# A change to a kernel

A Trainium2 kernel in Tile for eight cores. Each change is traced through the code before it is run; then its result is given, and at the end why.

## The inputs

From the reference program:

~~~python
kernel_name = 'mk_seq_preln_d1_jaxref_r8_865fb7'
~~~

The reference program's inputs, by name, type and shape, before any split over the cores:

~~~text
L0_attn_hidden_states: bfloat16 [8, 256, 256]
L0_attn_wq: bfloat16 [2048, 256]
L0_attn_wk: bfloat16 [512, 256]
L0_attn_wv: bfloat16 [512, 256]
L0_attn_wo: bfloat16 [256, 2048]
L0_attn_wq_s: bfloat16 [2048, 256]
L0_attn_wk_s: bfloat16 [512, 256]
L0_attn_wv_s: bfloat16 [512, 256]
L0_attn_wo_s: bfloat16 [256, 2048]
L0_ffn_gate_kernel: bfloat16 [256, 8]
L0_ffn_w0_kernel: bfloat16 [8, 256, 512]
L0_ffn_w1_kernel: bfloat16 [8, 256, 512]
L0_ffn_wo_kernel: bfloat16 [8, 512, 256]
~~~

## The kernel

This version passes the check below.

~~~python
import numpy as np
import ml_dtypes
from concourse import bass, mybir
from concourse.libnrt import PhysicalAddress, get_dma_mask_from_physical, logical_to_physical_core_id
F32 = mybir.dt.float32
BF = mybir.dt.bfloat16
AF = mybir.ActivationFunctionType
ALU = mybir.AluOpType
MESH = ("core_a", "core_b", "hbm")
def input_shard_spec():
    return {"L0_attn_hidden_states": (MESH, None, None)}
def _consts():
    inv = 1.0 / 500000.0 ** (np.arange(0, 64, 2, dtype=np.float64) / 64)
    ang = np.arange(256, dtype=np.float64)[None, :] * inv[:, None]
    cos = np.tile(np.cos(ang), (4, 1))
    sin = np.tile(np.sin(ang), (4, 1))
    mask = np.where(np.arange(128)[:, None] > np.arange(128)[None, :], -1e30, 0.0)
    return np.concatenate([cos, cos, -sin, sin, np.eye(128), mask, mask, mask, mask], axis=1).astype(ml_dtypes.bfloat16)
def _address(arm, rank):
    logical = arm.logical - arm.logical % 8 + rank
    return PhysicalAddress.from_phys(logical_to_physical_core_id(logical, arm.node_id_4) % 128, node_id=arm.node_id_4)
def kernel(tc, ins, outs):
    nc = tc.nc
    x_d = ins["L0_attn_hidden_states"]
    out_d = outs[0]
    cst_d = nc.inline_tensor(_consts(), name="rope_ident")
    groups = [list(range(8))]
    from contextlib import ExitStack
    with ExitStack() as ctx:
        cp = ctx.enter_context(tc.sbuf_pool(name="cp", bufs=1))
        wp = ctx.enter_context(tc.sbuf_pool(name="wp", bufs=1))
        sm = ctx.enter_context(tc.sbuf_pool(name="sm", bufs=2))
        x_sb = cp.tile([128, 2, 256], BF, name="x_sb")
        nc.sync.dma_start(out=x_sb[:], in_=x_d[0].rearrange("(q p) c -> p q c", p=128))
        idt = cp.tile([128, 640], BF, name="idt")
        nc.scalar.dma_start(out=idt[:], in_=cst_d[:, 1024:1664])
        ident = idt[:, 0:128]
        cst = cp.tile([128, 1024], BF, name="cst")
        coscos = cst[:, 0:512].rearrange("p (a b) -> p a b", a=2)
        sinsin = cst[:, 512:1024].rearrange("p (a b) -> p a b", a=2)
        nc.scalar.preload_act_table(AF.Exp)
        wk_n = wp.tile([128, 4, 256], BF, name="wk_n")
        wq_n = [wp.tile([128, 4, 256], BF, name=f"wq_n{b}") for b in range(2)]
        wq_v = ins["L0_attn_wq"][:, :].rearrange("(n b p) c -> n p b c", p=128, n=4)
        nc.scalar.dma_start(out=wk_n[:], in_=ins["L0_attn_wk"][:, :].rearrange("(b p) c -> p b c", p=128))
        for b in range(2):
            nc.scalar.dma_start(out=wq_n[b][:], in_=wq_v[b])
        nc.scalar.dma_start(out=cst[:], in_=cst_d[:, 0:1024])
        wq_p = wp.tile([128, 2048], BF, name="wq_p")
        wq_g = ins["L0_attn_wq"][1024:2048, :].rearrange("(i jh d) c -> i d jh c", i=4, d=32)
        for i in range(4):
            nc.sync.dma_start(out=wq_p[32 * i:32 * i + 32, :].rearrange("p (a c) -> p a c", c=256), in_=wq_g[i])
        wqT = wp.tile([128, 2, 1024], BF, name="wqT")
        wqT1 = wp.tile([128, 16, 128], BF, name="wqT1")
        wvT = wp.tile([128, 2, 512], BF, name="wvT")
        woT = wp.tile([128, 16, 256], BF, name="woT")
        nc.sync.dma_start_transpose(out=wvT[:], in_=ins["L0_attn_wv"][:, :])
        nc.sync.dma_start_transpose(out=wqT1[:], in_=wq_p[:])
        nc.sync.dma_start_transpose(out=woT[:], in_=ins["L0_attn_wo"][:, :])
        gk = cp.tile([128, 2, 8], BF, name="gk")
        nc.sync.dma_start(out=gk[:], in_=ins["L0_ffn_gate_kernel"][:, :].rearrange("(k p) e -> p k e", p=128))
        w0, w1, wo = [], [], []
        for e in range(8):
            for lst, nm, k in ((w0, "w0", 2), (w1, "w1", 2), (wo, "wo", 4)):
                t = wp.tile([128, k, 1024 // k], BF, name=f"{nm}_{e}")
                nc.sync.dma_start(out=t[:], in_=ins[f"L0_ffn_{nm}_kernel"][e].rearrange("(k p) m -> p k m", p=128))
                lst.append(t)
        nhalf = cp.tile([128, 1], F32, name="nhalf")
        nc.gpsimd.memset(nhalf[:], -0.5)
        v_sb = cp.tile([128, 2, 8, 65], BF, name="v_sb")
        nc.gpsimd.memset(v_sb[:, :, :, 64:65], 1.0)
        def stats(src, q):
            st = sm.tile([128, 6], F32, name="st", tag="st", bufs=4)
            mv = sm.tile([128, 2], F32, name="mv", tag="mv", bufs=4)
            rs = sm.tile([128, 1], F32, name="rs", tag="rs", bufs=4)
            nc.vector.bn_stats(out=st[:], in_=src[:, q, :])
            nc.vector.bn_aggr(out=mv[:], in_=st[:])
            nc.vector.tensor_scalar(out=rs[:], in0=mv[:, 1:2], scalar1=1e-5, scalar2=None, op0=ALU.add)
            nc.gpsimd.tensor_tensor(out=rs[:], in0=rs[:], in1=nhalf[:], op=ALU.pow)
            return mv, rs
        def scale(dst, src, q, mv, rs):
            return nc.vector.tensor_scalar(out=dst[:, q, :], in0=src[:, q, :], scalar1=mv[:, 0:1], scalar2=rs[:, 0:1],
                                           op0=ALU.subtract, op1=ALU.mult)
        xn = cp.tile([128, 2, 256], BF, name="xn")
        for q in range(2):
            xn_ins = scale(xn, x_sb, q, *stats(x_sb, q))
        xnT = cp.tile([128, 2, 256], BF, name="xnT")
        wkT = wp.tile([128, 2, 1024 // 2], BF, name="wkT")
        kR = cp.tile([128, 2, 2, 256], BF, name="kR")
        qR = cp.tile([128, 8, 2, 256], BF, name="qR")
        o_sb = cp.tile([128, 2, 2048], BF, name="o_sb")
        oT = cp.tile([128, 2, 16, 128], BF, name="oT")
        x1 = cp.tile([128, 2, 256], F32, name="x1")
        rl_all = cp.tile([128, 16, 4, 1], F32, name="rl_all")
        ones = cp.tile([128, 1], BF, name="ones")
        nc.vector.memset(ones[:], 1.0)
        with tc.psum_pool(name="psA", bufs=2, reuse_waits="tile") as ps, tc.manual_schedule(engines={mybir.EngineType.PE, mybir.EngineType.Pool}):
            def mtile(dt, shape):
                return ps.tile(shape, dt, name="m", tag="m", bufs=4)
            def w_transpose(src):
                m = mtile(BF, [128, 2, 512])
                for cc in range(2):
                    for b in range(4):
                        nc.tensor.transpose(m[:, cc, b * 128:(b + 1) * 128], src[:, b, cc * 128:(cc + 1) * 128], ident)
                return m
            def x_transpose():
                m = mtile(BF, [128, 2, 256])
                for q in range(2):
                    for cc in range(2):
                        nc.tensor.transpose(m[:, cc, q * 128:(q + 1) * 128], xn[:, q, cc * 128:(cc + 1) * 128], ident)
                nc.vector.tensor_copy(out=xnT[:], in_=m[:])
            rope_n = [0]
            def rope(m, dst):
                raw = sm.tile([128, 2, 256], BF, name="raw", tag="raw", bufs=4)
                t1 = sm.tile([128, 2, 256], BF, name="t1", tag="t1", bufs=4)
                t2 = sm.tile([128, 2, 256], BF, name="t2", tag="t2", bufs=4)
                nc.scalar.copy(out=raw[:], in_=m[:])
                nc.vector.tensor_tensor(out=t1[:], in0=raw[:], in1=coscos, op=ALU.mult)
                nc.vector.tensor_tensor(out=t2[:], in0=raw[:, ::-1, :], in1=sinsin, op=ALU.mult)
                rope_n[0] += 1
                eng = nc.gpsimd if 4 <= rope_n[0] <= 8 else nc.vector
                eng.tensor_tensor(out=dst, in0=t1[:], in1=t2[:], op=ALU.add)
            def proj(stat):
                m = mtile(F32, [128, 2, 256])
                for h in range(2):
                    for cc in range(2):
                        nc.tensor.matmul(m[:, h, :], lhsT=stat(h, cc), rhs=xnT[:, cc, :],
                                         start=cc == 0, stop=cc == 1)
                return m
            def wk_block():
                m = w_transpose(wk_n)
                for cc in range(2):
                    for G in range(2):
                        nc.scalar.copy(
                            out=wkT[:, cc, G * 256:(G + 1) * 256].rearrange("p (h i d) -> p i h d", h=2, i=4),
                            in_=m[:, cc, G * 256:(G + 1) * 256].rearrange("p (i h d) -> p i h d", i=4, h=2))
            def wq_block(b):
                m = w_transpose(wq_n[b])
                for cc in range(2):
                    dst = wqT[:, cc, :].rearrange("p (jh i d) -> p i jh d", jh=8, i=4)[:, 2 * b:2 * b + 2]
                    src = m[:, cc, :].rearrange("p (i jh d) -> p i jh d", i=2, jh=8)
                    if cc == 0:
                        nc.scalar.copy(out=dst, in_=src)
                    else:
                        nc.vector.tensor_copy(out=dst, in_=src)
            def q_tile(t):
                def stat(h, cc):
                    if t < 4:
                        c0 = t * 256 + h * 128
                        return wqT[:, cc, c0:c0 + 128]
                    return wqT1[:, (t - 4) * 4 + h * 2 + cc, :]
                rope(proj(stat), qR[:, t])
            def k_tile(G):
                rope(proj(lambda h, cc: wkT[:, cc, G * 256 + h * 128:G * 256 + h * 128 + 128]), kR[:, G])
            def v_proj(kt):
                m = mtile(F32, [128, 512])
                for cc in range(2):
                    nc.tensor.matmul(m[:], lhsT=xnT[:, cc, kt * 128:(kt + 1) * 128], rhs=wvT[:, cc, :],
                                     start=cc == 0, stop=cc == 1)
                nc.scalar.copy(out=v_sb[:, kt, :, 0:64], in_=m[:].rearrange("p (g d) -> p g d", g=8))
            def scores(u):
                G, cols = u
                n = len(cols) * 128
                P = sm.tile([128, 4, 512], BF, name="P", tag="P", bufs=3)
                sp = [ps.tile([128, 2, 512], F32, name="s", tag="s", bufs=2) for _ in range(2)]
                c = 0
                while c < len(cols):
                    t, qt, kt = cols[c]
                    w = 2 if cols[c + 1:c + 2] == [(t, qt + 1, kt)] else 1
                    for h in range(2):
                        for i in range(4):
                            r = slice(32 * i, 32 * i + 32)
                            nc.tensor.matmul(sp[i // 2][:, i % 2, c * 128:(c + w) * 128],
                                             lhsT=kR[r, G, h, kt * 128:(kt + 1) * 128],
                                             rhs=qR[r, t, h, qt * 128:(qt + w) * 128],
                                             start=h == 0 and c == 0, stop=False)
                    c += w
                diag = [c for c, (t, qt, kt) in enumerate(cols) if qt == kt]
                runs = [(0, 4)] if len(diag) == 4 else [(c, 1) for c in diag]
                for i in range(4):
                    for c, w in runs:
                        nc.tensor.matmul(sp[i // 2][:, i % 2, c * 128:(c + w) * 128], lhsT=ident,
                                         rhs=idt[:, 128:128 + w * 128], start=False, stop=c == runs[-1][0])
                for pr in range(2):
                    last_exp[0] = nc.scalar.activation(out=P[:, 2 * pr:2 * pr + 2, 0:n], in_=sp[pr][:, :, 0:n],
                                                       func=AF.Exp, scale=0.125)
                return u, P
            def attend(uP):
                (G, cols), P = uP
                for t, qt in sorted({(t, qt) for t, qt, kt in cols}):
                    o = mtile(F32, [128, 4, 65])
                    for i in range(4):
                        for kt in range(qt + 1):
                            c = cols.index((t, qt, kt)) * 128
                            nc.tensor.matmul(o[:, i, :], lhsT=P[:, i, c:c + 128], rhs=v_sb[:, kt, 4 * G + i, :],
                                             start=kt == 0, stop=kt == qt)
                    rl = rl_all[:, t * 2 + qt]
                    nc.vector.reciprocal(out=rl, in_=o[:, :, 64:65])
                    nc.vector.tensor_tensor(out=o_sb[:, qt, :].rearrange("p (g j d) -> p j g d", g=8, j=4)[:, t % 4, 4 * G:4 * G + 4, :],
                                            in0=o[:, :, 0:64], in1=rl.broadcast_to([128, 4, 64]), op=ALU.mult)
            def chunks(G, jp):
                return [(4 * G + i) * 2 + jp for i in range(4)]
            def o_transpose(G, pairs, dve=False):
                m = mtile(BF, [128, 8, 128])
                for x, (jp, qt) in enumerate(pairs):
                    for k, n in enumerate(chunks(G, jp)):
                        nc.tensor.transpose(m[:, x * 4 + k, :], o_sb[:, qt, n * 128:(n + 1) * 128], ident)
                for x, (jp, qt) in enumerate(pairs):
                    dst = oT[:, qt].rearrange("p (g jp) k -> p jp g k", jp=2)[:, jp, 4 * G:4 * G + 4, :]
                    (nc.scalar.copy if x and not dve else nc.vector.tensor_copy)(out=dst, in_=m[:, x * 4:x * 4 + 4])
            def out_proj(qt):
                m = mtile(F32, [128, 256])
                for n in range(16):
                    nc.tensor.matmul(m[:], lhsT=oT[:, qt, n, :], rhs=woT[:, n, :], start=n == 0, stop=n == 15)
                nc.vector.tensor_tensor(out=x1[:, qt, :], in0=m[:], in1=x_sb[:, qt, :], op=ALU.add)
            def pre_moe(q):
                mv, rs = stats(x1, q)
                scale(xh, x1, q, mv, rs)
                scale(xf, x1, q, mv, rs)
                nc.vector.tensor_tensor(out=xl[:, q, :], in0=xf[:, q, :], in1=xh[:, q, :], op=ALU.subtract)
            def x_tr(q, lo=False):
                src, dst = (xl, xlT) if lo else (xh, xhT)
                m = mtile(BF, [128, 2, 128])
                for cc in range(2):
                    nc.tensor.transpose(m[:, cc, :], src[:, q, cc * 128:(cc + 1) * 128], ident)
                nc.vector.tensor_copy(out=dst[:, q], in_=m[:])
            def gate(q):
                m = mtile(F32, [128, 8])
                for n in range(4):
                    nc.tensor.matmul(m[:], lhsT=(xhT, xlT)[n // 2][:, q, n % 2, :], rhs=gk[:, n % 2, :], start=n == 0, stop=n == 3)
                lg = sm.tile([128, 8], F32, name="lg")
                nc.vector.tensor_copy(out=lg[:], in_=m[:])
                top = sm.tile([128, 8], F32, name="top")
                th = sm.tile([128, 2], F32, name="th")
                c1 = sm.tile([128, 8], F32, name="c1")
                nc.vector.max(out=top[:], in_=lg[:])
                nc.vector.tensor_tensor(out=th[:, 0:1], in0=top[:, 0:1], in1=top[:, 1:2], op=ALU.subtract)
                nc.scalar.activation(out=th[:, 0:1], in_=th[:, 0:1], func=AF.Tanh, scale=0.5)
                nc.vector.tensor_scalar(out=th[:, 1:2], in0=th[:, 0:1], scalar1=-0.5, scalar2=0.5, op0=ALU.mult, op1=ALU.add)
                nc.vector.tensor_scalar(out=c1[:], in0=lg[:], scalar1=top[:, 0:1], scalar2=th[:, 0:1],
                                        op0=ALU.is_equal, op1=ALU.mult)
                nc.vector.tensor_scalar(out=comb[:, q, :], in0=lg[:], scalar1=top[:, 1:2], scalar2=th[:, 1:2],
                                        op0=ALU.is_ge, op1=ALU.mult)
                nc.vector.tensor_tensor(out=comb[:, q, :], in0=comb[:, q, :], in1=c1[:], op=ALU.add)
            def up(q, e):
                h = ps.tile([128, 2, 512], F32, name="h", tag="s", bufs=2)
                for n, w_ in enumerate((w0, w1)):
                    for mc in range(4):
                        for cc in range(2):
                            nc.tensor.matmul(h[:, n, mc * 128:(mc + 1) * 128], lhsT=w_[e][:, cc, mc * 128:(mc + 1) * 128],
                                             rhs=xhT[:, q, cc, :], start=cc == 0, stop=cc == 1)
                sl = sm.tile([128, 512], BF, name="sl", tag="sl", bufs=3)
                it = sm.tile([128, 4, 128], BF, name="it", tag="it", bufs=5)
                nc.scalar.activation(out=sl[:], in_=h[:, 0, :], func=AF.Silu)
                nc.vector.tensor_tensor(out=it[:].rearrange("p a b -> p (a b)"), in0=h[:, 1, :], in1=sl[:], op=ALU.mult)
                return q, e, it
            def down(q, e, it):
                y = mtile(F32, [128, 256])
                for k in range(4):
                    nc.tensor.matmul(y[:], lhsT=it[:, k, :], rhs=wo[e][:, k, :], start=k == 0, stop=k == 3)
                nc.vector.scalar_tensor_tensor(out=(ob if e == 7 else x1)[:, q, :], in0=y[:], scalar=comb[:, q, e:e + 1],
                                               in1=x1[:, q, :], op0=ALU.mult, op1=ALU.add)
            def unsafe_rows():
                lim = sm.tile([128, 2], F32, name="lim")
                bad = sm.tile([128, 2], BF, name="bad")
                cnt = sm.tile([1, 2], mybir.dt.int32, name="cnt")
                flat = rl_all[:].rearrange("p a b c -> p (a b c)")
                nc.vector.tensor_reduce(out=lim[:, 0:1], in_=flat, axis=mybir.AxisListType.X, op=ALU.min)
                nc.vector.tensor_reduce(out=lim[:, 1:2], in_=flat, axis=mybir.AxisListType.X, op=ALU.max)
                nc.vector.tensor_scalar(out=bad[:, 0:1], in0=lim[:, 0:1], scalar1=1e-30, scalar2=None, op0=ALU.is_lt)
                nc.vector.tensor_scalar(out=bad[:, 1:2], in0=lim[:, 1:2], scalar1=1e30, scalar2=None, op0=ALU.is_gt)
                m = mtile(F32, [1, 2])
                nc.tensor.matmul(m[:], lhsT=ones[:], rhs=bad[:], start=True, stop=True)
                nc.vector.tensor_scalar(out=cnt[:, 0:1], in0=m[:, 0:1], scalar1=m[:, 1:2], scalar2=None, op0=ALU.add)
                return cnt
            def safe_attention():
                for t in range(8):
                    G = t // 4
                    for i in range(4):
                        r = slice(32 * i, 32 * i + 32)
                        c0 = ((4 * G + i) * 4 + t % 4) * 64
                        for qt in range(2):
                            nk = (qt + 1) * 128
                            S = mtile(F32, [128, 256])
                            for h in range(2):
                                nc.tensor.matmul(S[:, 0:nk], lhsT=qR[r, t, h, qt * 128:(qt + 1) * 128], rhs=kR[r, G, h, 0:nk],
                                                 start=h == 0, stop=False)
                            nc.tensor.matmul(S[:, qt * 128:nk], lhsT=idt[:, 128:256], rhs=ident, start=False, stop=True)
                            mx = sm.tile([128, 2], F32, name="mx")
                            nc.vector.tensor_reduce(out=mx[:, 0:1], in_=S[:, 0:nk], axis=mybir.AxisListType.X, op=ALU.max)
                            nc.vector.tensor_scalar(out=mx[:, 1:2], in0=mx[:, 0:1], scalar1=-0.125, scalar2=None, op0=ALU.mult)
                            Ps = sm.tile([128, 2, 128], BF, name="Ps")
                            nc.scalar.activation(out=Ps[:, 0:qt + 1, :].rearrange("p a b -> p (a b)"), in_=S[:, 0:nk], func=AF.Exp,
                                                 bias=mx[:, 1:2], scale=0.125)
                            pm = mtile(BF, [128, 2, 128])
                            pT = sm.tile([128, 2, 128], BF, name="pT")
                            for kt in range(qt + 1):
                                nc.tensor.transpose(pm[:, kt, :], Ps[:, kt, :], ident)
                            nc.vector.tensor_copy(out=pT[:, 0:qt + 1, :], in_=pm[:, 0:qt + 1, :])
                            o = mtile(F32, [128, 65])
                            for kt in range(qt + 1):
                                nc.tensor.matmul(o[:], lhsT=pT[:, kt, :], rhs=v_sb[:, kt, 4 * G + i, :], start=kt == 0, stop=kt == qt)
                            nc.vector.reciprocal(out=mx[:, 0:1], in_=o[:, 64:65])
                            nc.vector.tensor_scalar(out=o_sb[:, qt, c0:c0 + 64], in0=o[:, 0:64], scalar1=mx[:, 0:1], scalar2=None,
                                                    op0=ALU.mult)
                for qt in range(2):
                    for G in range(2):
                        o_transpose(G, [(0, qt), (1, qt)])
                    out_proj(qt)
                    pre_moe(qt)
                    x_tr(qt)
                    x_tr(qt, True)
                    gate(qt)
                    for e in range(8):
                        down(*up(qt, e))
            last_exp = [None]
            U = [(0, [(t, 0, 0), (t, 1, 0), (t, 1, 1)]) for t in range(4)]
            U.append((1, [(t, 0, 0) for t in range(4, 8)]))
            U += [(1, [(t, 1, kt) for t in (a, a + 1) for kt in range(2)]) for a in (4, 6)]
            xh = cp.tile([128, 2, 256], BF, name="xh")
            xf = cp.tile([128, 2, 256], F32, name="xf")
            xl = cp.tile([128, 2, 256], BF, name="xl")
            xhT = cp.tile([128, 2, 2, 128], BF, name="xhT")
            xlT = cp.tile([128, 2, 2, 128], BF, name="xlT")
            comb = cp.tile([128, 2, 8], F32, name="comb")
            ob = cp.tile([128, 2, 256], BF, name="ob")
            every = [cp.tile([128, 7, 256], BF, name=f"every{q}") for q in range(2)]
            junk = cp.tile([128, 512], BF, name="junk")
            nc.vector.memset(junk[:], 0.0)
            jp = ps.tile([128, 2, 512], F32, name="jp", tag="s", bufs=2)
            for n in range(9):
                nc.tensor.matmul(jp[:, n % 2, :], lhsT=junk[:, 0:128], rhs=junk[:], start=True, stop=True)
            with tc.issue_after(xn_ins.ins):
                wk_block()
            x_transpose()
            wq_block(0)
            wq_block(1)
            k_tile(0)
            q_tile(0)
            q_tile(1)
            v_proj(0)
            v_proj(1)
            q_tile(2)
            p0 = scores(U[0])
            q_tile(3)
            p1 = scores(U[1])
            attend(p0)
            k_tile(1)
            q_tile(4)
            p2 = scores(U[2])
            attend(p1)
            q_tile(5)
            q_tile(6)
            q_tile(7)
            p3 = scores(U[3])
            attend(p2)
            o_transpose(0, [(0, 0), (0, 1)])
            p4 = scores(U[4])
            attend(p3)
            p5 = scores(U[5])
            o_transpose(0, [(1, 0), (1, 1)])
            attend(p4)
            p6 = scores(U[6])
            o_transpose(1, [(0, 0), (1, 0)], True)
            attend(p5)
            out_proj(0)
            pre_moe(0)
            with tc.issue_after(last_exp[0].ins):
                nc.scalar.preload_act_table(AF.Silu)
                attend(p6)
                x_tr(0)
                pend = [up(0, 0)]
                o_transpose(1, [(0, 1), (1, 1)])
                x_tr(0, True)
                pend.append(up(0, 1))
                out_proj(1)
                pre_moe(1)
                pend.append(up(0, 2))
                gate(0)
                down(*pend[0])
                cnt = unsafe_rows()
                order = [(0, e) for e in range(8)] + [(1, e) for e in range(8)]
                for n in range(3, 16):
                    pend.append(up(*order[n]))
                    down(*pend[n - 2])
                    if n == 5:
                        x_tr(1)
                    if n == 6:
                        x_tr(1, True)
                    if n == 8:
                        gate(1)
                    if n == 10:
                        with tc.high_priority():
                            E = mybir.EngineType
                            n_unsafe = nc.values_load(cnt[0:1, 0:1], engines=[E.PE, E.Activation, E.DVE, E.Pool],
                                                      min_val=0, max_val=256)
                down(*pend[14])
                down(*pend[15])
                with tc.If(n_unsafe > 0, preferred_fallthrough_block=False):
                    safe_attention()
            with tc.collective(replica_groups=groups, shared_outs=[h[:] for h in every], sems=2) as cc:
                for arm in tc.SwitchCoreId([mybir.EngineType.Pool, mybir.EngineType.SP], n=128):
                    rank = arm.logical % 8
                    root = _address(arm, 0)
                    if rank:
                        for q in range(2):
                            cc.remote_dma(every[q][:, rank - 1, :], ob[:, q, :], remote_sem=cc.sems[q], pid=root.pnc,
                                          routing_id=root.rid, dma_engine_mask=get_dma_mask_from_physical(arm.pa.phys, root.phys))
                    else:
                        nc.sync.dma_start(out=out_d[0].rearrange("(q p) d -> p q d", p=128), in_=ob[:])
                        cc.wait_entry_barrier(synchronizes=[h[:] for h in every])
                        total = sum(get_dma_mask_from_physical(_address(arm, r).phys, arm.pa.phys).bit_count() for r in range(1, 8))
                        for q in range(2):
                            cc.wait_inc(cc.sems[q], total, acquire=[every[q][:]])
                            nc.sync.dma_start(out=out_d[1:8, q * 128:(q + 1) * 128, :].rearrange("r p d -> p r d"), in_=every[q][:])
~~~

## The check

Each version is built for the chip and then run in the instruction-level simulator with its race detector on. The run must end, and the outputs must be finite and agree with the reference within bounds. A version can fail by a data race, a semaphore race, a deadlock, NaN or inf, wrong values, a read of memory that it has not written, or a refusal by the build. The simulator fills memory that was never written with NaN and refuses most reads of bytes that still belong to an earlier tile. Tile gives a tile its slot at its first write; tiles of one tag take their slots in the order in which the code first writes them, while other ready work may be reordered; a deadlock over slots is found when the kernel is built. The race detector takes semaphore waits and drains, with what follows from them, as order. Queue order serves between TensorE's matmuls and transposes, except in the row-tile case below; on another engine it does not order a compute instruction's write after an earlier compute instruction's read, whatever the distance. It also counts as data races, when nothing orders them, two engines on one PSUM bank and 32-partition quadrant, reads included; two matmuls from different row tiles of one tiling mode into one bank and quadrant; and two Pool instructions in which different Q7 cores both read or both write the same 16 partitions, the cores being counted from each operand's start partition. A wait on an engine's compute instruction covers its earlier compute instructions. Most reads of SBUF or PSUM bytes last written under another tensor's name are refused, padding included.

## Change 1, to the kernel above

~~~diff
--- before.py
+++ after.py
@@ -7,6 +7,9 @@
 AF = mybir.ActivationFunctionType
 ALU = mybir.AluOpType
 MESH = ("core_a", "core_b", "hbm")
+SLOTS = 64
+DENSE = 2
+NS = 8 - DENSE
 def input_shard_spec():
     return {"L0_attn_hidden_states": (MESH, None, None)}
 def _consts():
@@ -15,7 +18,9 @@
     cos = np.tile(np.cos(ang), (4, 1))
     sin = np.tile(np.sin(ang), (4, 1))
     mask = np.where(np.arange(128)[:, None] > np.arange(128)[None, :], -1e30, 0.0)
-    return np.concatenate([cos, cos, -sin, sin, np.eye(128), mask, mask, mask, mask], axis=1).astype(ml_dtypes.bfloat16)
+    tri = np.triu(np.ones((128, 128)))
+    slot = np.tile(np.arange(1, SLOTS + 1, dtype=np.float64), (128, 1))
+    return np.concatenate([cos, cos, -sin, sin, np.eye(128), mask, mask, mask, mask, tri, slot], axis=1).astype(ml_dtypes.bfloat16)
 def _address(arm, rank):
     logical = arm.logical - arm.logical % 8 + rank
     return PhysicalAddress.from_phys(logical_to_physical_core_id(logical, arm.node_id_4) % 128, node_id=arm.node_id_4)
@@ -59,6 +64,8 @@
         nc.sync.dma_start_transpose(out=woT[:], in_=ins["L0_attn_wo"][:, :])
         gk = cp.tile([128, 2, 8], BF, name="gk")
         nc.sync.dma_start(out=gk[:], in_=ins["L0_ffn_gate_kernel"][:, :].rearrange("(k p) e -> p k e", p=128))
+        dsp = cp.tile([128, 128 + SLOTS], BF, name="dsp")
+        nc.sync.dma_start(out=dsp[:], in_=cst_d[:, 1664:1792 + SLOTS])
         w0, w1, wo = [], [], []
         for e in range(8):
             for lst, nm, k in ((w0, "w0", 2), (w1, "w1", 2), (wo, "wo", 4)):
@@ -96,7 +103,7 @@
         nc.vector.memset(ones[:], 1.0)
         with tc.psum_pool(name="psA", bufs=2, reuse_waits="tile") as ps, tc.manual_schedule(engines={mybir.EngineType.PE, mybir.EngineType.Pool}):
             def mtile(dt, shape):
-                return ps.tile(shape, dt, name="m", tag="m", bufs=4)
+                return ps.tile(shape, dt, name="m", tag="m", bufs=3)
             def w_transpose(src):
                 m = mtile(BF, [128, 2, 512])
                 for cc in range(2):
@@ -224,7 +231,7 @@
                 for cc in range(2):
                     nc.tensor.transpose(m[:, cc, :], src[:, q, cc * 128:(cc + 1) * 128], ident)
                 nc.vector.tensor_copy(out=dst[:, q], in_=m[:])
-            def gate(q):
+            def gate(q, gather=True):
                 m = mtile(F32, [128, 8])
                 for n in range(4):
                     nc.tensor.matmul(m[:], lhsT=(xhT, xlT)[n // 2][:, q, n % 2, :], rhs=gk[:, n % 2, :], start=n == 0, stop=n == 3)
@@ -242,36 +249,87 @@
                 nc.vector.tensor_scalar(out=comb[:, q, :], in0=lg[:], scalar1=top[:, 1:2], scalar2=th[:, 1:2],
                                         op0=ALU.is_ge, op1=ALU.mult)
                 nc.vector.tensor_tensor(out=comb[:, q, :], in0=comb[:, q, :], in1=c1[:], op=ALU.add)
+                if gather:
+                    nc.vector.tensor_scalar(out=sel[:, q, :], in0=lg[:], scalar1=top[:, 1:2], scalar2=None, op0=ALU.is_ge)
+            def pairs(v, q):
+                v = v.rearrange("p (a b) -> p a b", b=2)
+                return v[:, :, ::-1] if q else v
+            def place(q):
+                m = mtile(F32, [128, 8])
+                nc.tensor.matmul(m[:], lhsT=dsp[:, 0:128], rhs=sel[:, q, :], start=True, stop=True)
+                nc.vector.tensor_tensor(out=pos[:, q, :], in0=m[:], in1=sel[:, q, :], op=ALU.mult)
+                nc.vector.tensor_tensor(
+                    out=Pm[:, q].rearrange("p (a b) k -> p a b k", b=2),
+                    in0=dsp[:, 128:128 + SLOTS].unsqueeze(1).unsqueeze(1).broadcast_to([128, NS // 2, 2, SLOTS]),
+                    in1=pairs(pos[:, q, DENSE:8], q).unsqueeze(3).broadcast_to([128, NS // 2, 2, SLOTS]), op=ALU.is_equal)
+                nc.gpsimd.tensor_tensor(
+                    out=Wm[:, q].rearrange("p (a b) k -> p a b k", b=2),
+                    in0=Pm[:, q].rearrange("p (a b) k -> p a b k", b=2),
+                    in1=pairs(comb[:, q, DENSE:8], q).unsqueeze(3).broadcast_to([128, NS // 2, 2, SLOTS]), op=ALU.mult)
+            def gather(q):
+                for cc in range(2):
+                    m = mtile(F32, [128, NS // 2, 2, SLOTS])
+                    nc.tensor.matmul(m[:].rearrange("p a b k -> p (a b k)"), lhsT=xh[:, q, cc * 128:(cc + 1) * 128],
+                                     rhs=Pm[:, q].rearrange("p e k -> p (e k)"), start=True, stop=True)
+                    dst = xg[:, cc].rearrange("p (a b) s k -> p a (b s) k", b=2)
+                    dst = dst[:, :, 2:0:-1, :] if q else dst[:, :, 0::3, :]
+                    (nc.vector.tensor_copy if cc else nc.scalar.copy)(out=dst, in_=m[:])
+            def unplace(q):
+                m = mtile(BF, [128, NS // 2, 128])
+                for a in range(NS // 2):
+                    nc.tensor.transpose(m[:, a, :], Wm[:, q, 2 * a:2 * a + 2, :].rearrange("p b k -> p (b k)"), ident)
+                nc.vector.tensor_copy(out=WT[:, q], in_=m[:])
             def up(q, e):
+                return q, e, hidden(e, lambda cc: xhT[:, q, cc, :])
+            def up_g(e):
+                return e, hidden(e, lambda cc: xg[:, cc, e - DENSE].rearrange("p s k -> p (s k)"))
+            def down_g(e, it):
+                y = mtile(F32, [128, 256])
+                for k in range(4):
+                    nc.tensor.matmul(y[:], lhsT=it[:, k, :], rhs=wo[e][:, k, :], start=k == 0, stop=k == 3)
+                ys = sm.tile([128, 256], BF, name="ys", tag="ys", bufs=3)
+                nc.scalar.copy(out=ys[:], in_=y[:])
+                return e, ys
+            def spread(e, ys):
+                a, b = divmod(e - DENSE, 2)
+                for q in range(2):
+                    r = slice((b ^ q) * 64, (b ^ q) * 64 + 64)
+                    nc.tensor.matmul(acc[:, q, :], lhsT=WT[r, q, a, :], rhs=ys[r, :], start=e == DENSE and q == 0,
+                                     stop=e == 7 and q == 1)
+            def hidden(e, rhs):
                 h = ps.tile([128, 2, 512], F32, name="h", tag="s", bufs=2)
                 for n, w_ in enumerate((w0, w1)):
                     for mc in range(4):
                         for cc in range(2):
                             nc.tensor.matmul(h[:, n, mc * 128:(mc + 1) * 128], lhsT=w_[e][:, cc, mc * 128:(mc + 1) * 128],
-                                             rhs=xhT[:, q, cc, :], start=cc == 0, stop=cc == 1)
+                                             rhs=rhs(cc), start=cc == 0, stop=cc == 1)
                 sl = sm.tile([128, 512], BF, name="sl", tag="sl", bufs=3)
                 it = sm.tile([128, 4, 128], BF, name="it", tag="it", bufs=5)
                 nc.scalar.activation(out=sl[:], in_=h[:, 0, :], func=AF.Silu)
                 nc.vector.tensor_tensor(out=it[:].rearrange("p a b -> p (a b)"), in0=h[:, 1, :], in1=sl[:], op=ALU.mult)
-                return q, e, it
-            def down(q, e, it):
+                return it
+            def down(q, e, it, last=None):
                 y = mtile(F32, [128, 256])
                 for k in range(4):
                     nc.tensor.matmul(y[:], lhsT=it[:, k, :], rhs=wo[e][:, k, :], start=k == 0, stop=k == 3)
-                nc.vector.scalar_tensor_tensor(out=(ob if e == 7 else x1)[:, q, :], in0=y[:], scalar=comb[:, q, e:e + 1],
-                                               in1=x1[:, q, :], op0=ALU.mult, op1=ALU.add)
-            def unsafe_rows():
-                lim = sm.tile([128, 2], F32, name="lim")
-                bad = sm.tile([128, 2], BF, name="bad")
-                cnt = sm.tile([1, 2], mybir.dt.int32, name="cnt")
+                nc.vector.scalar_tensor_tensor(out=(ob if e == last else x2)[:, q, :], in0=y[:], scalar=comb[:, q, e:e + 1],
+                                               in1=(x2 if e else x1)[:, q, :], op0=ALU.mult, op1=ALU.add)
+            def checks():
+                lim = sm.tile([128, 3], F32, name="lim")
+                bad = sm.tile([128, 4], BF, name="bad")
+                cnt = cp.tile([1, 2], mybir.dt.int32, name="cnt")
                 flat = rl_all[:].rearrange("p a b c -> p (a b c)")
                 nc.vector.tensor_reduce(out=lim[:, 0:1], in_=flat, axis=mybir.AxisListType.X, op=ALU.min)
                 nc.vector.tensor_reduce(out=lim[:, 1:2], in_=flat, axis=mybir.AxisListType.X, op=ALU.max)
                 nc.vector.tensor_scalar(out=bad[:, 0:1], in0=lim[:, 0:1], scalar1=1e-30, scalar2=None, op0=ALU.is_lt)
                 nc.vector.tensor_scalar(out=bad[:, 1:2], in0=lim[:, 1:2], scalar1=1e30, scalar2=None, op0=ALU.is_gt)
+                nc.vector.tensor_reduce(out=lim[:, 2:3], in_=pos[:, :, DENSE:8], axis=mybir.AxisListType.XY, op=ALU.max)
+                nc.vector.tensor_scalar(out=bad[:, 2:3], in0=lim[:, 2:3], scalar1=float(SLOTS), scalar2=None, op0=ALU.is_gt)
+                nc.vector.tensor_tensor(out=bad[:, 0:1], in0=bad[:, 0:1], in1=bad[:, 1:2], op=ALU.add)
+                nc.vector.tensor_tensor(out=bad[:, 1:2], in0=bad[:, 0:1], in1=bad[:, 2:3], op=ALU.add)
                 m = mtile(F32, [1, 2])
-                nc.tensor.matmul(m[:], lhsT=ones[:], rhs=bad[:], start=True, stop=True)
-                nc.vector.tensor_scalar(out=cnt[:, 0:1], in0=m[:, 0:1], scalar1=m[:, 1:2], scalar2=None, op0=ALU.add)
+                nc.tensor.matmul(m[:], lhsT=ones[:], rhs=bad[:, 0:2], start=True, stop=True)
+                nc.vector.tensor_copy(out=cnt[:], in_=m[:])
                 return cnt
             def safe_attention():
                 for t in range(8):
@@ -310,9 +368,11 @@
                     pre_moe(qt)
                     x_tr(qt)
                     x_tr(qt, True)
-                    gate(qt)
+                    gate(qt, False)
+            def dense_moe():
+                for qt in range(2):
                     for e in range(8):
-                        down(*up(qt, e))
+                        down(*up(qt, e), last=7)
             last_exp = [None]
             U = [(0, [(t, 0, 0), (t, 1, 0), (t, 1, 1)]) for t in range(4)]
             U.append((1, [(t, 0, 0) for t in range(4, 8)]))
@@ -323,6 +383,14 @@
             xhT = cp.tile([128, 2, 2, 128], BF, name="xhT")
             xlT = cp.tile([128, 2, 2, 128], BF, name="xlT")
             comb = cp.tile([128, 2, 8], F32, name="comb")
+            x2 = cp.tile([128, 2, 256], F32, name="x2")
+            sel = cp.tile([128, 2, 8], BF, name="sel")
+            pos = cp.tile([128, 2, 8], BF, name="pos")
+            Pm = cp.tile([128, 2, NS, SLOTS], BF, name="Pm")
+            Wm = cp.tile([128, 2, NS, SLOTS], BF, name="Wm")
+            xg = cp.tile([128, 2, NS, 2, SLOTS], BF, name="xg")
+            WT = cp.tile([128, 2, NS // 2, 128], BF, name="WT")
+            acc = ps.tile([128, 2, 256], F32, name="acc", tag="acc", bufs=1)
             ob = cp.tile([128, 2, 256], BF, name="ob")
             every = [cp.tile([128, 7, 256], BF, name=f"every{q}") for q in range(2)]
             junk = cp.tile([128, 512], BF, name="junk")
@@ -373,31 +441,47 @@
                 o_transpose(1, [(0, 1), (1, 1)])
                 x_tr(0, True)
                 pend.append(up(0, 1))
+                gate(0)
                 out_proj(1)
                 pre_moe(1)
-                pend.append(up(0, 2))
-                gate(0)
+                place(0)
                 down(*pend[0])
-                cnt = unsafe_rows()
-                order = [(0, e) for e in range(8)] + [(1, e) for e in range(8)]
-                for n in range(3, 16):
-                    pend.append(up(*order[n]))
-                    down(*pend[n - 2])
-                    if n == 5:
-                        x_tr(1)
-                    if n == 6:
-                        x_tr(1, True)
-                    if n == 8:
-                        gate(1)
-                    if n == 10:
+                down(*pend[1])
+                gather(0)
+                x_tr(1)
+                x_tr(1, True)
+                pend.append(up(1, 0))
+                gate(1)
+                unplace(0)
+                pend.append(up(1, 1))
+                place(1)
+                down(*pend[2])
+                down(*pend[3])
+                gather(1)
+                cnt = checks()
+                unplace(1)
+                hs, ys = [], []
+                for e in range(DENSE, 8):
+                    hs.append(up_g(e))
+                    if len(hs) > 1:
+                        ys.append(down_g(*hs[-2]))
+                    if len(ys) > 1:
+                        spread(*ys[-2])
+                    if e == 4:
                         with tc.high_priority():
                             E = mybir.EngineType
-                            n_unsafe = nc.values_load(cnt[0:1, 0:1], engines=[E.PE, E.Activation, E.DVE, E.Pool],
-                                                      min_val=0, max_val=256)
-                down(*pend[14])
-                down(*pend[15])
-                with tc.If(n_unsafe > 0, preferred_fallthrough_block=False):
-                    safe_attention()
+                            engines = [E.PE, E.Activation, E.DVE, E.Pool]
+                            n_redo = nc.values_load(cnt[0:1, 1:2], engines=engines, min_val=0, max_val=512)
+                ys.append(down_g(*hs[-1]))
+                spread(*ys[-2])
+                spread(*ys[-1])
+                for q in range(2):
+                    nc.vector.tensor_tensor(out=ob[:, q, :], in0=acc[:, q, :], in1=x2[:, q, :], op=ALU.add)
+                with tc.If(n_redo > 0, preferred_fallthrough_block=False):
+                    n_unsafe = nc.values_load(cnt[0:1, 0:1], engines=engines, min_val=0, max_val=256)
+                    with tc.If(n_unsafe > 0):
+                        safe_attention()
+                    dense_moe()
             with tc.collective(replica_groups=groups, shared_outs=[h[:] for h in every], sems=2) as cc:
                 for arm in tc.SwitchCoreId([mybir.EngineType.Pool, mybir.EngineType.SP], n=128):
                     rank = arm.logical % 8
~~~

### Trace

1. The hunks, in order.
 - Constants `SLOTS = 64`, `DENSE = 2`, `NS = 6`.
 - `_consts` grows by `tri` (128 columns) and `slot` (64): columns 1664 to 1855.
 - New SBUF tile `dsp` [128, 192] with one SP DMA.
 - Tag "m" falls from 4 to 3 bufs.
 - `gate` gains a flag and writes `sel`.
 - New `pairs`, `place`, `gather`, `unplace`, `up_g`, `down_g`, `spread`; `up` splits into `hidden`.
 - `down` writes `x2`, or `ob` when `e == last`.
 - `unsafe_rows` becomes `checks`, with `bad` widened and `cnt` placed in `cp`.
 - `safe_attention` loses its expert loop to `dense_moe`.
 - New tiles `x2, sel, pos, Pm, Wm, xg, WT`, and PSUM `acc`, tag "acc", bufs 1.
 - The tail is reordered, with nested Ifs.

2. Constants and `dsp`. The old block ends at 1024+640 = 1664. `dsp` reads 1664:1856, which is 192 columns into a 192-column tile. `np.triu` gives `tri[k, m] = 1` for k <= m, so `lhsT=dsp[:, 0:128]` yields an inclusive count over tokens. Values 1..64 and counts to 128 are exact in bf16. Closed.

3. PSUM space. "m" takes 3 banks. "s" holds [128,2,512] F32, two banks each with bufs 2, so 4 banks. `acc` is 2*256*4 = 2048 bytes, so 1 bank. 3+4+1 = 8, the whole of PSUM, which fits.

4. Does tag "m" with three slots lock? Each m tile is filled by PE and drained by ACT or DVE right after, with nothing waiting on a later m tile. In `safe_attention` the order is S, pm, o, and S is read by the Exp that produces `Ps` before pm is written. `gather` drains each m before `up_g` needs it. No cycle appears.

5. `place`. `sel` is written by `gate(q)` before `place(q)` reads it: `gate(0)` precedes `place(0)`, and `gate(1)` precedes `place(1)`. The first operation has one PSUM input, `m`, and one SBUF input. The is_equal operands have free shape [3,2,64]; for q = 1 `pairs` reverses the inner pair, giving three free dimensions, which the Trainium skill's scalar-operand page lists for the tensor_tensor layout. The Pool multiply reads only SBUF (`Pm`, `comb`) and writes `Wm`. Legal.

6. `gather` and its layout. m is 3*2*64 = 384 F32, 1536 bytes, inside one bank. `dst` views (b s) as four blocks. For q = 0, `0::3` takes blocks 0 and 3: (b0,s0) and (b1,s1). For q = 1, `2:0:-1` takes blocks 2 then 1: (b1,s0) and (b0,s1). With the q = 1 pair reversed, position 0 is expert b=1, which lands in block 2, expert b=1. Each `xg[:, cc, e]` therefore holds 128 columns fully written by the two gathers, before `up_g(2)`. Consistent.

7. `unplace` and `spread` indices. `WT[0:64, q]` holds pair position 0: b=0 for q=0, b=1 for q=1. `spread` uses `(b ^ q) * 64`: b=0,q=0 gives 0; b=0,q=1 gives 64; b=1,q=0 gives 64; b=1,q=1 gives 0. `ys` rows follow `s k`, where b=0 has q=0 at s=0 and b=1 has q=0 at s=1. The numbers match the weights.

8. Is the accumulation group on `acc` sound? Only e=2, q=0 has start, clearing the bits of the one bank. The q=1 matmul that follows has start False, finds clear bits in columns 256..511 and overwrites; later ones add. The flags are right provided the matmuls execute in order.

9. Are two matmuls of `spread` ordered in that bank? First trip, e=2: a=0, b=0. q=0 reads rows 0..63 of `WT` and `ys`, and writes `acc[:, 0, :]`, bytes 0..1023. q=1 reads rows 64..127 and writes `acc[:, 1, :]`, bytes 1024..2047 of the same bank. Both have 128 output columns, so all four quadrants are written by each. Both contract 64 rows: two different row tiles of one tiling mode, back to back on PE. Middle trip e=5 (a=1, b=1): q=0 on rows 64..127, q=1 on 0..63, again one bank. Last trip e=7 is the same shape.

10. Does something order the pair? No instruction stands between the two matmuls, their inputs are ready together, and both belong to one engine, so no semaphore falls between them. The Trainium skill's PSUM page says that row tiles may not access one bank at the same time, that the chip does not restrict this, and that two TensorE writes from different row tiles of one tiling mode into one bank and quadrant raise the collision error. Disjoint columns do not help, since the conflict goes by bank and quadrant. Nor does Tile's bank tracking, which gives two TensorE instructions queue order only. The check says that queue order does not serve across row tiles of one tiling mode in one bank and quadrant.

11. Does older code do the same harmlessly? In `scores`, row tile i writes `sp[i // 2][:, i % 2, ...]`, where each `i % 2` slice is 512 F32, a whole bank. Four row tiles thus have four banks. `acc` has 256-column halves, so the two row tiles share one bank. The difference is real.

12. Remaining places. `down` for e=0 reads `x1` and writes `x2`; e=1 reads `x2`; `ob` is written from `acc` and `x2`, and by `dense_moe` at e=7. `x1` stays intact for the redo. `bad[:, 3]` is never read; the matmul takes `bad[:, 0:2]`, both written. `lim[:, 2:3]` is a max over `pos`, written by both `place` calls before `checks`. `cnt` is copied whole into int32 [1,2]. `acc` is read after the last spread. Nothing else fails.

13. Weighing. Layouts, slots and bank total close. The pair in `spread` meets on every trip: two row tiles, one bank, the same quadrants, no wait between. It does not depend on data or schedule, since PE follows program order with the two adjacent. The forecast is a data race of the PSUM bank kind, first met at `spread` for e=2.

Verdict before the run: it fails with a data race (chance of passing: 7 in 100).

### Result

The version failed with a data race.

~~~text
concourse.bass_interp.WorkerRaceCondition: Worker process crashed during simulation: 1 (exit code 1), 2 (exit code 1), 3 (exit code 1), 4 (exit code 1), 5 (exit code 1), 6 (exit code 1), 7 (exit code 1), 8 (exit code 1)
Worker 1 raised bass_rust.PsumBankConflict: PSUM bank conflict (core 0): PE WRITE(acc_229) and the earlier PE WRITE(acc_229) both use PSUM bank 0, partitions 0-31, and nothing orders them: the earlier instruction is PE instruction #1238 and engine PE is only synchronized with PE instructions through #1196. PSUM collision: two Tensor Engine matmuls from different row tiles (stationary operands at SBUF partitions 0 and 64, tiling mode 64x128) write the same PSUM bank quadrant (partitions 0-127 and 0-127) without ordering. The PE array runs different row tiles of one tiling mode concurrently; on  [cut]
Prior Instruction I-1189 :  PE Matmult wait:S[Activation_88]>=46 out=[dt.float32@acc_229_set:[[512, 128], [1, 256]]] in=[dt.bfloat16@ys_1159_set:[[256, 64], [1, 256]], dt.bfloat16@WT_228_set:[[768, 64], [1, 128]]] start_tensor_calc=True stop_tensor_calc=False tile_size=(64, 128) tile_position=(0, 0) ldweights=False  layer=timed_kernel
Current Instruction I-1190 :  PE Matmult out=[dt.float32@acc_229_set+256:[[512, 128], [1, 256]]] in=[dt.bfloat16@ys_1159_set+16384:[[256, 64], [1, 256]], dt.bfloat16@WT_228_set+49536:[[768, 64], [1, 128]]] start_tensor_calc=False stop_tensor_calc=False tile_size=(64, 128) tile_position=(64, 0) ldweights=False  layer=timed_kernel
Prior Instruction Traceback:
File "kernel.py", line 469, in kernel
spread(*ys[-2])
File "kernel.py", line 297, in spread
nc.tensor.matmul(acc[:, q, :], lhsT=WT[r, q, a, :], rhs=ys[r, :], start=e == DENSE and q == 0,
~~~

## Trying a fix

Steps 9 and 10 found this fault. In `spread` for e=2, I-1189 reads rows from partition 0 and I-1190 from 64, both in tiling mode 64x128 and both into bank 0 of `acc_229`; PE is synchronized only through #1196, before #1238. A repair needs one row tile for every `acc` write, across experts too.

~~~diff
--- before.py
+++ after.py
@@ -288,12 +288,13 @@
                 for k in range(4):
                     nc.tensor.matmul(y[:], lhsT=it[:, k, :], rhs=wo[e][:, k, :], start=k == 0, stop=k == 3)
-                ys = sm.tile([128, 256], BF, name="ys", tag="ys", bufs=3)
-                nc.scalar.copy(out=ys[:], in_=y[:])
-                return e, ys
-            def spread(e, ys):
                 a, b = divmod(e - DENSE, 2)
                 for q in range(2):
                     r = slice((b ^ q) * 64, (b ^ q) * 64 + 64)
-                    nc.tensor.matmul(acc[:, q, :], lhsT=WT[r, q, a, :], rhs=ys[r, :], start=e == DENSE and q == 0,
+                    nc.scalar.copy(out=yp[r, a, q, :], in_=y[r, :])
+                return e, yp
+            def spread(e, ys):
+                a, b = divmod(e - DENSE, 2)
+                for q in range(2 * b):
+                    nc.tensor.matmul(acc[:, q, :], lhsT=WT[:, q, a, :], rhs=ys[:, a, q, :], start=a == 0 and q == 0,
                                      stop=e == 7 and q == 1)
             def hidden(e, rhs):
@@ -391,4 +392,5 @@
             xg = cp.tile([128, 2, NS, 2, SLOTS], BF, name="xg")
             WT = cp.tile([128, 2, NS // 2, 128], BF, name="WT")
+            yp = cp.tile([128, NS // 2, 2, 256], BF, name="yp")
             acc = ps.tile([128, 2, 256], F32, name="acc", tag="acc", bufs=1)
             ob = cp.tile([128, 2, 256], BF, name="ob")
~~~

Each expert's two 64-row halves go to the rows of `yp` that match `WT`. After the odd expert of a pair, two 128-row matmuls add both experts, so all six writes of `acc` use the full array and queue order serves. `yp` takes 3072 bytes per partition; PSUM stays at eight banks. The risk is a later fault that the stop hid: the final addition, the nested `If` or the numeric bounds with bf16 weights. Chance of passing: 85 in 100.

The patched version passed the check.

The pass confirms that the paired, 128-row form of `spread` is accepted; it bears out the values from the `yp` rows and flags only if `dense_moe` did not overwrite `ob`. It was not run on a chip. The patch cures the fault: the halves meet in one array pass. "A repair needs one row tile for every `acc` write" is too strict; a wait between the writes would also serve. Given up: an even expert's spreading now waits for the odd one, and ScalarE makes twelve half copies instead of six.

## Why change 1 failed

The deciding rule: TensorE writes from different row tiles of one mode into one PSUM bank and quadrant need an order that queue order does not give. It stands in the check and in the Trainium skill's PSUM page. The fault is not the simulator's alone: that page gives the collision error as measured at four or more FP32 columns per matmul, and these write 256. Before the change there was no `spread`, and each row tile in `scores` had its own bank.

The trace in hindsight. Steps 9 to 11 decided it: two row tiles, two 256-column halves of one bank, no wait, against whole banks in `scores`.

Step 10 is false in "their inputs are ready together, and both belong to one engine, so no semaphore falls between them": one engine alone does not exclude a wait. What holds is that I-1190 is printed without a wait: its rows of `ys` come from the same ScalarE copy as those of I-1189, and I-1189's wait on Activation already covered that copy.

The recounts hold: 3+4+1 banks, 1664 to 1855, 1536 bytes for `gather`, and the `(b ^ q) * 64` table, which the patch reuses to place the rows of `yp`. The pass of the patched version, which keeps the other parts, leaves the slot count standing at the build, and the layouts in the simulator unless `dense_moe` overwrote `ob`; it does not show whether the branch under `n_redo > 0` was taken.

To carry over. When a matmul takes a partition slice of its operands, list the row tile and the output bank of each other TensorE matmul that no wait orders against it; different row tiles of one mode need separate banks or quadrants, or an order between them, and disjoint columns are not enough.
